# A change to a kernel

A Trainium2 kernel in Tile. Each change is traced through the code before it is run; then its result is given, and at the end why.

## The inputs

The reference program's inputs, by name, type and shape:

~~~text
x: float32 [16, 64, 64, 128]
L0_conv_wf0: float32 [128, 128]
L0_conv_uf0: float32 [128, 128]
L0_conv_bf0: float32 [128]
L0_conv_wf1: float32 [128, 128]
L0_conv_uf1: float32 [128, 128]
L0_conv_bf1: float32 [128]
L0_conv_wi: float32 [128, 128]
L0_conv_ui: float32 [128, 128]
L0_conv_bi: float32 [128]
L0_conv_wo: float32 [128, 128]
L0_conv_uo: float32 [128, 128]
L0_conv_bo: float32 [128]
L0_conv_wc: float32 [128, 128]
L0_conv_uc: float32 [128, 128]
L0_conv_bc: float32 [128]
L1_attn_gamma: float32 [128]
L1_attn_beta: float32 [128]
L1_attn_w_qkv: float32 [128, 384]
L1_attn_w_out: float32 [128, 128]
L1_attn_b_out: float32 [128]
L1_attn_conv_w: float32 [8, 1, 33, 1]
L1_ffn_W: float32 [128, 128]
L1_ffn_V: float32 [128, 128]
L1_ffn_gamma: float32 [128]
L1_ffn_beta: float32 [128]
~~~

## The kernel

This version passes the check below. Parts that the changes do not touch are left out, as marked.

~~~python
from contextlib import ExitStack
import concourse.bass as bass
import concourse.tile as tile
from concourse import bass_isa, mybir
from concourse.masks import make_identity
from concourse._compat import with_exitstack
F32 = mybir.dt.float32
AF = mybir.ActivationFunctionType
ALU = mybir.AluOpType
AX = mybir.AxisListType
PSUM = bass.MemoryType.PSUM
DRAM = bass.MemoryType.DRAM
P = 128
# ... lines 14 to 19 left out
def group_stats(nc, tc, x, ident, mhalf, gmean, grstd):
    B, D0, D1, F = x.shape
    N = D0 * D1
    K = N // P
    GS = 4
    with ExitStack() as ctx:
        cp = ctx.enter_context(tc.tile_pool(name="gs_c", bufs=1))
        ld = ctx.enter_context(tc.tile_pool(name="gs_ld", bufs=3))
        sp = ctx.enter_context(tc.tile_pool(name="gs_s", bufs=2))
# ... lines 29 to 37 left out
        mv = cp.tile([P, B, 2], F32, name="gs_mv")
# ... lines 39 to 41 left out
            st = sp.tile([P, K // 4, 6], F32, tag="st", name="gs_st")
# ... lines 43 to 59 left out
        var = cp.tile([P, B], F32, name="gs_var")
        nc.vector.tensor_copy(var, vg)
        inv_std(nc, cp, grstd, var, mhalf, "gs")
def lstm_grid(nc, tc, x, w, u, bias, ident, mhalf, gmean, grstd, t1, acc):
    B, D0, D1, F = x.shape
    C = 32
    T = P // B
    xv = x.rearrange("b i j f -> (i j) b f")
    tv = t1.rearrange("b n f -> n b f")
    with ExitStack() as ctx:
        cp = ctx.enter_context(tc.tile_pool(name="ls_c", bufs=1))
        ld = ctx.enter_context(tc.tile_pool(name="ls_ld", bufs=6))
        wk = ctx.enter_context(tc.tile_pool(name="ls_wk", bufs=3))
        sm = ctx.enter_context(tc.tile_pool(name="ls_sm", bufs=4))
        ps_z = ctx.enter_context(tc.tile_pool(name="ls_psz", bufs=5, space=PSUM))
        ps_t = ctx.enter_context(tc.tile_pool(name="ls_pst", bufs=1, space=PSUM))
# ... lines 76 to 90 left out
        for d in range(D0 + D1 - 1):
            lo, hi = max(0, d - D1 + 1), min(d, D0 - 1) + 1
            hp, hn = hs[(d + 1) % 2], hs[d % 2]
            cpv, cn = cs[(d + 1) % 2], cs[d % 2]
            for i0 in range(lo, hi, C):
                n = min(C, hi - i0)
                ncol = n * B
                tiles = [(k, i0 + k * T, min(T, hi - i0 - k * T)) for k in range(-(-n // T))]
                xt = ld.tile([P, 4, F], F32, tag="xt", name="ls_xt")
# ... lines 100 to 102 left out
                xp = ps_t.tile([P, 4 * P], F32, tag="xp", name="ls_xp")
# ... lines 104 to 106 left out
                nc.vector.tensor_tensor(
                    xn[:, :n], xp[:, :ncol].rearrange("p (c b) -> p c b", b=B),
                    gmean[:, None, :].to_broadcast([P, n, B]), ALU.subtract,
                )
                nc.gpsimd.tensor_tensor(xn[:, :n], xn[:, :n], grstd[:, None, :].to_broadcast([P, n, B]), ALU.mult)
# ... lines 112 to 118 left out
                hsum = wk.tile([P, C * B], F32, tag="hsum", name="ls_hsum")
                nc.vector.tensor_add(hsum[:, :ncol], hu, hl)
                gates = []
                for g, hin in enumerate((hu, hl, hsum[:, :ncol], hsum[:, :ncol], hsum[:, :ncol])):
                    z = ps_z.tile([P, C * B], F32, tag="z", name="ls_z")
                    nc.tensor.matmul(z[:, :ncol], wt[g], xr, start=True, stop=False)
                    nc.tensor.matmul(z[:, :ncol], ut[g], hin, start=False, stop=True)
                    a = wk.tile([P, C * B], F32, tag=f"g{g}", name=f"ls_g{g}")
                    nc.scalar.activation(a[:, :ncol], z[:, :ncol], AF.Tanh if g == 4 else AF.Sigmoid, bias=bt[g])
                    gates.append(a[:, :ncol])
                f0, f1, it, ot, cand = gates
                nc.vector.tensor_mul(f0, f0, cu)
                nc.gpsimd.tensor_mul(f1, f1, cl)
                nc.vector.tensor_mul(it, it, cand)
                nc.vector.tensor_add(f0, f0, f1)
                nc.vector.tensor_add(co, f0, it)
                nc.scalar.activation(cand, co, AF.Tanh)
                nc.vector.tensor_mul(ho, ot, cand)
# ... lines 137 to 166 stand in the diff
def double_inv_std(nc, pool, r1, r2, v2, var, mhalf, tag):
    inv_std(nc, pool, r1, var, mhalf, tag + "a")
    nc.gpsimd.tensor_mul(v2, r1, r1)
    nc.gpsimd.tensor_mul(v2, v2, var)
    inv_std(nc, pool, r2, v2, mhalf, tag + "b")
def column(nc, pool, vec, name):
    a = pool.tile([P, 1], F32, name=name)
    nc.sync.dma_start(out=a, in_=vec.rearrange("(p o) -> p o", o=1))
    return a
def head_mask(nc, pool, heads):
    mask = pool.tile([P, heads], F32, name="head_mask")
    nc.gpsimd.memset(mask, 1.0)
    dh = P // heads
    for base, sign in ((0, 1), (dh - 1, -1)):
        nc.gpsimd.affine_select(
            out=mask, in_=mask, compare_op=ALU.is_ge, fill=0.0, base=base,
# ... lines 183 to 191 stand in the diff
    return a
def landmarks(nc, tc, acc, gamma, beta, wqkv, mask, ident, ql, kl, pinvT):
    B, M = ql.shape[1:]
    H = mask.shape[1]
    NP = H // 2
    W = NP * P
    ITERS = 6
    GROUP = 4
    with ExitStack() as ctx:
        cp = ctx.enter_context(tc.tile_pool(name="lm_c", bufs=1))
        wk = ctx.enter_context(tc.tile_pool(name="lm_wk", bufs=GROUP))
        ps = ctx.enter_context(tc.tile_pool(name="lm_ps", bufs=8, space=PSUM))
        def bank():
            return ps.tile([P, NP, P], F32, tag="bank", name="lm_bank")
        gm = cp.tile([P, 1], F32, name="lm_gm")
        nc.vector.tensor_scalar(gm, gamma, 1.0 / M, None, ALU.mult)
        xl = cp.tile([P, M, B], F32, name="lm_xl")
        nc.vector.tensor_scalar(xl, acc, gm, beta, ALU.mult, ALU.add)
        step = 512 // B
        for w, (dst, scale) in enumerate(((ql, 0.25), (kl, 1.0))):
            for i in range(0, M, step):
                p = ps.tile([P, step, B], F32, tag="bank", name="lm_bank")
                nc.tensor.matmul(p, wqkv[:, w * P : (w + 1) * P], xl[:, i : i + step, :], start=True, stop=True)
                nc.scalar.activation(dst[:, :, i : i + step].rearrange("p b i -> p i b"), p, AF.Copy, scale=scale)
        eyes = []
        for v in (7.0, 15.0, 13.0):
            e = cp.tile([P, NP, P], F32, name=f"lm_eye{int(v)}")
            nc.vector.tensor_scalar(e, ident[:, None, :].to_broadcast([P, NP, P]), v, None, ALU.mult)
            eyes.append(e)
        X = cp.tile([P, B, NP, P], F32, name="lm_x")
# ... lines 222 to 224 left out
        for b in range(B):
            qm = by_head(nc, wk, ql[:, b, :], mask, "lm_qm")
            s = ps.tile([P, NP, M], F32, tag="bank", name="lm_bank")
# ... lines 228 to 246 left out
        top = cp.tile([P, 2], F32, name="lm_top")
# ... lines 248 to 264 left out
        for b0 in range(0, B, GROUP):
            bs = range(b0, min(b0 + GROUP, B))
            z, zT = {}, {}
            for b in bs:
                z[b] = wk.tile([P, NP, P], F32, tag="z", name="lm_z")
                zT[b] = wk.tile([P, NP, P], F32, tag="zT", name="lm_zT")
                nc.vector.tensor_scalar(z[b], XT[:, b], z_scale, None, ALU.mult)
                nc.vector.tensor_scalar(zT[b], X[:, b], z_scale, None, ALU.mult)
            for it in range(ITERS):
                a, xzT = {}, {}
                for b in bs:
                    a[b] = eye_minus(0, products(XT[:, b], z[b]), "a")
                    t = products(z[b], XT[:, b])
                    xzT[b] = wk.tile([P, NP, P], F32, tag="xzT", name="lm_xzT")
                    nc.scalar.copy(xzT[b], t)
                for b in bs:
                    a[b] = eye_minus(1, products(xzT[b], a[b]), "b")
                for b in bs:
                    a[b] = eye_minus(2, products(xzT[b], a[b]), "a")
                for b in bs:
                    pT = products(a[b], zT[b])
                    if it + 1 < ITERS:
                        p = products(zT[b], a[b])
                        z[b] = wk.tile([P, NP, P], F32, tag="z", name="lm_z")
                        nc.scalar.mul(z[b], p, 0.25)
                        zT[b] = wk.tile([P, NP, P], F32, tag="zT", name="lm_zT")
                        nc.scalar.mul(zT[b], pT, 0.25)
                    else:
                        zT[b] = wk.tile([P, NP, P], F32, tag="zT", name="lm_zT")
# ... lines 294 to 301 stand in the diff
        ps = ctx.enter_context(tc.tile_pool(name="cb_ps", bufs=2, space=PSUM))
        flat = dram.tile([P * (row + 1)], F32, name="cb_flat")
        zero = sp.tile([P, row + 1], F32, name="cb_zero")
        nc.vector.memset(zero, 0.0)
        nc.sync.dma_start(out=flat.rearrange("(m c) -> m c", m=P), in_=zero)
        first = P - KS // 2
        nc.sync.dma_start(
            out=flat.rearrange("(m c) -> m c", m=P)[:, :row].rearrange("m (h c) -> m h c", h=H)[:, :, first : first + KS],
            in_=conv_w.rearrange("h a k c -> (a c) h k").to_broadcast([P, H, KS]),
        )
        tm = sp.tile([P, H, 3, P], F32, name="cb_tm")
        nc.sync.dma_start(out=tm.rearrange("m h s p -> m (h s p)"), in_=flat[: P * row].rearrange("(m c) -> m c", m=P))
        for h in range(H):
            t = ps.tile([P, 3, P], F32, tag="t", name="cb_t")
            for s in range(3):
                nc.tensor.transpose(t[:, s, :], tm[:, h, s, :], ident)
            nc.vector.tensor_copy(bands[:, h], t[:, 1, :])
# ... lines 319 to 583 stand in the diff
    L = N // CH
    S = 8
    NB = L // S
    GI = 2
    FLIGHT = 4
    WARM = 12
    AGREE = 2.0 ** -18
    NG = B // GI
    W = GI * CH
    with ExitStack() as ctx:
        cp = ctx.enter_context(tc.tile_pool(name="rc_c", bufs=1))
        vT = cp.tile([P, P], F32, name="rc_vT")
        scale = cp.tile([P, 1], F32, name="rc_scale")
        shift = cp.tile([P, 1], F32, name="rc_shift")
        res = cp.tile([P, NG], F32, name="rc_res")
        with ExitStack() as fast:
            lx = fast.enter_context(tc.tile_pool(name="rc_lx", bufs=3))
            wsp = fast.enter_context(tc.tile_pool(name="rc_wsp", bufs=FLIGHT * NB))
            tp = fast.enter_context(tc.tile_pool(name="rc_tp", bufs=4))
            st = fast.enter_context(tc.tile_pool(name="rc_st", bufs=FLIGHT))
            ps_z = fast.enter_context(tc.tile_pool(name="rc_psz", bufs=4, space=PSUM))
            ps_t = fast.enter_context(tc.tile_pool(name="rc_pst", bufs=4, space=PSUM))
            v = cp.tile([P, P], F32, name="rc_v")
            nc.sync.dma_start(out=v, in_=ffn_v)
            vp = ps_t.tile([P, 4, P], F32, tag="t", name="rc_t")
            nc.tensor.transpose(vp[:, 0, :], v, ident)
            nc.vector.tensor_copy(vT, vp[:, 0, :])
            mv = cp.tile([P, 2], F32, name="rc_mv")
            nc.vector.bn_aggr(mv, wx_stats.rearrange("p c s -> p (c s)"))
# ... lines 613 to 616 left out
            class Group:
                pass
            def begin(g):
                gr = Group()
# ... lines 621 to 624 left out
                half = N // 2
                for i in range(GI):
                    for h in range(2):
# ... lines 628 to 631 left out
                        for k in reversed(range(NB)):
                            src = w[:, :, k * S : (k + 1) * S].rearrange("p c s -> p s c")
# ... lines 634 to 638 left out
                gr.a = st.tile([P, GI, CH], F32, tag="a", name="rc_a")
                gr.b = st.tile([P, GI, CH], F32, tag="b", name="rc_b")
                gr.y0 = st.tile([P, GI, CH], F32, tag="y0", name="rc_y0")
# ... lines 642 to 660 left out
            def step(gr, s):
                y = gr.ws[s // S][:, s % S]
                nc.vector.tensor_add(y, product(gr), y)
                nc.scalar.activation(y, y, AF.Sigmoid)
                gr.last = y
# ... lines 666 to 668 left out
                tt = tp.tile([P, GI, S, H], F32, tag="tt", name="rc_tt")
# ... lines 670 to 702 left out
def in_order(nc, tc, wx, t2, vT, scale, shift, ident, out):
    B, H, N = wx.shape
    SB = 512 // B
    with ExitStack() as ctx:
        cp = ctx.enter_context(tc.tile_pool(name="io_c", bufs=1))
        ld = ctx.enter_context(tc.tile_pool(name="io_ld", bufs=1))
        wk = ctx.enter_context(tc.tile_pool(name="io_wk", bufs=1))
        ps_z = ctx.enter_context(tc.tile_pool(name="io_psz", bufs=4, space=PSUM))
        ps_t = ctx.enter_context(tc.tile_pool(name="io_pst", bufs=2, space=PSUM))
        state = cp.tile([P, B], F32, name="io_state")
        nc.vector.memset(state, 0.0)
        with tc.For_i(0, N, P) as n0:
            wt = ld.tile([P, B, P], F32, tag="wt", name="io_wt")
            nc.gpsimd.dma_start(out=wt, in_=wx[:, :, bass.ds(n0, P)].rearrange("b h t -> h b t"))
            tt = ld.tile([P, B, H], F32, tag="tt", name="io_tt")
# ... lines 718 to 721 left out
            last = state
            for s in range(0, P, SB):
                z = ps_z.tile([P, SB, B], F32, tag="z", name="io_z")
                nc.tensor.matmul(z, ident, ws[:, s : s + SB, :], start=True, stop=True)
                for t in range(SB):
                    nc.tensor.matmul(z[:, t, :], vT, last, start=False, stop=True, skip_group_check=True)
                    last = ys[:, s + t, :]
                    nc.scalar.activation(last, z[:, t, :], AF.Sigmoid)
            nc.vector.tensor_copy(state, last)
            for b in range(0, B, 4):
                yp = ps_t.tile([P, 4, P], F32, tag="t", name="io_t")
                for k in range(4):
                    nc.tensor.transpose(yp[:, k, :], ys[:, :, b + k], ident)
                nc.vector.tensor_add(tt[:, b : b + 4, :], yp, tt[:, b : b + 4, :])
            nc.gpsimd.dma_start(out=out[:, bass.ds(n0, P), :].rearrange("b t f -> t b f"), in_=tt)
GATES = ("f0", "f1", "i", "o", "c")
_INS = (
    ["x"]
    + [f"L0_conv_{k}{g}" for g in GATES for k in "wub"]
    + [f"L1_attn_{k}" for k in ("gamma", "beta", "w_qkv", "w_out", "b_out", "conv_w")]
    + [f"L1_ffn_{k}" for k in ("W", "V", "gamma", "beta")]
# ... lines 743 to 745 left out
def kernel_body(ctx: ExitStack, tc: tile.TileContext, ins: dict, out: bass.AP):
    nc = tc.nc
    x = ins["x"]
    B, D0, D1, F = x.shape
    N = D0 * D1
    HEADS = ins["L1_attn_conv_w"].shape[0]
    const = ctx.enter_context(tc.tile_pool(name="const", bufs=1))
    dram = ctx.enter_context(tc.tile_pool(name="scratch", bufs=1, space=DRAM))
    ident = const.tile([P, P], F32, name="ident")
    make_identity(nc, ident)
    mhalf = const.tile([P, 32], F32, name="mhalf")
    nc.gpsimd.memset(mhalf, -0.5)
    mask = head_mask(nc, const, HEADS)
    wqkv = const.tile([P, 3 * P], F32, name="wqkv")
    nc.sync.dma_start(out=wqkv, in_=ins["L1_attn_w_qkv"])
# ... lines 761 to 767 stand in the diff
    wx_stats = const.tile([P, B * N // 512, 6], F32, name="wx_stats")
    with tc.tile_pool(name="lmk", bufs=1) as lmk:
        ql = lmk.tile([P, B, D0], F32, name="ql")
        kl = lmk.tile([P, B, D0], F32, name="kl")
        with tc.tile_pool(name="first", bufs=1) as first:
            acc = first.tile([P, D0, B], F32, name="acc")
            gmean = first.tile([P, B], F32, name="gmean")
            grstd = first.tile([P, B], F32, name="grstd")
            group_stats(nc, tc, x, ident, mhalf, gmean, grstd)
            lw = [[ins[f"L0_conv_{k}{g}"] for g in GATES] for k in "wub"]
            lstm_grid(nc, tc, x, *lw, ident, mhalf, gmean, grstd, t1, acc)
            landmarks(nc, tc, acc, gamma, beta, wqkv, mask, ident, ql, kl, pinvT)
        attention(
            nc, tc, t1, gamma, beta, wqkv, ins["L1_attn_w_out"], ins["L1_attn_b_out"], ins["L1_attn_conv_w"],
            ins["L1_ffn_W"], mask, ident, mhalf, dram, ql, kl, pinvT, t2, wx, wx_stats,
        )
    recurrence(
        nc, tc, wx, wx_stats, t2, ins["L1_ffn_V"], fgamma, fbeta, ident, mhalf, out.rearrange("b i j f -> b (i j) f")
# ... lines 786 to 798 left out
        for i, (shape, dtype) in enumerate(_OUTS)
# ... lines 800 to 804 left out
~~~

## The check

Each version is built for the chip and then run in the instruction-level simulator with its race detector on. The run must end, and the outputs must be finite and agree with the reference within bounds. A version can fail by a data race, a semaphore race, a deadlock, NaN or inf, wrong values, a read of memory that it has not written, or a refusal by the build. The simulator fills memory that was never written with NaN and refuses most reads of bytes that still belong to an earlier tile. Tile gives a tile its slot at its first write; tiles of one tag take their slots in the order in which the code first writes them, while other ready work may be reordered; a deadlock over slots is found when the kernel is built.

## Change 1, to the kernel above

~~~diff
--- before.py
+++ after.py
@@ -137,30 +137,29 @@
                 hq = ps_t.tile([P, 4, P], F32, tag="hq", name="ls_hq")
                 for k, i, c in tiles:
                     nc.tensor.transpose(hq[: c * B, k, :], ho[:, k * P : k * P + c * B], ident)
-                tt = wk.tile([P, 4, F], F32, tag="tt", name="ls_tt")
-                mv = sm.tile([P, 4, 2], F32, tag="mv", name="ls_mv")
+                tt = wk.tile([P, 4, F + 4], F32, tag="tt", name="ls_tt")
                 for k, i, c in tiles:
                     q = c * B
-                    nc.vector.tensor_add(tt[:q, k, :], hq[:q, k, :], xt[:q, k, :])
-                    s = d + (D1 - 1) * i
-                    nc.sync.dma_start(out=tv[s : s + (D1 - 1) * (c - 1) + 1 : D1 - 1], in_=tt[:q, k, :])
+                    nc.vector.tensor_add(tt[:q, k, 0:F], hq[:q, k, :], xt[:q, k, :])
                     st = sm.tile([P, 6], F32, tag="st", name="ls_st")
-                    nc.vector.bn_stats(st[:q], tt[:q, k, :])
-                    nc.vector.bn_aggr(mv[:q, k, :], st[:q])
+                    nc.vector.bn_stats(st[:q], tt[:q, k, 0:F])
+                    nc.vector.bn_aggr(tt[:q, k, F : F + 2], st[:q])
                 full = [t for t in tiles if t[2] == T]
                 parts = [(P, 0, len(full))] if full else []
                 parts += [(c * B, k, k + 1) for k, i, c in tiles if c < T]
-                r1 = sm.tile([P, 4], F32, tag="r1", name="ls_r1")
                 r2 = sm.tile([P, 4], F32, tag="r2", name="ls_r2")
                 v2 = sm.tile([P, 4], F32, tag="v2", name="ls_v2")
                 for q, k0, k1 in parts:
-                    double_inv_std(nc, sm, r1[:q, k0:k1], r2[:q, k0:k1], v2[:q, k0:k1], mv[:q, k0:k1, 1], mhalf, "ls")
-                    nc.gpsimd.tensor_mul(r2[:q, k0:k1], r2[:q, k0:k1], r1[:q, k0:k1])
+                    var, r1, r12 = (tt[:q, k0:k1, F + j] for j in (1, 2, 3))
+                    double_inv_std(nc, sm, r1, r2[:q, k0:k1], v2[:q, k0:k1], var, mhalf, "ls")
+                    nc.gpsimd.tensor_mul(r12, r2[:q, k0:k1], r1)
                 yq = ps_t.tile([P, 4 * P], F32, tag="yq", name="ls_yq")
                 for k, i, c in tiles:
                     q = c * B
                     y = wk.tile([P, F], F32, tag="y", name="ls_y")
-                    nc.vector.tensor_scalar(y[:q], tt[:q, k, :], mv[:q, k, 0:1], r2[:q, k : k + 1], ALU.subtract, ALU.mult)
+                    nc.vector.tensor_scalar(y[:q], tt[:q, k, 0:F], tt[:q, k, F : F + 1], tt[:q, k, F + 3 :], ALU.subtract, ALU.mult)
+                    s = d + (D1 - 1) * i
+                    nc.sync.dma_start(out=tv[s : s + (D1 - 1) * (c - 1) + 1 : D1 - 1], in_=tt[:q, k, :])
                     nc.tensor.transpose(yq[:, k * P : k * P + q], y[:q], ident[:q, :q])
                 ar = acc[:, i0 : i0 + n].rearrange("p c b -> p (c b)")
                 nc.vector.tensor_add(ar, ar, yq[:, :ncol])
@@ -183,9 +182,9 @@
             pattern=[[-dh * sign, heads]], channel_multiplier=sign,
         )
     return mask
-def by_head(nc, pool, src, mask, name):
+def by_head(nc, pool, src, mask, name, bufs=None):
     heads, m = mask.shape[1], src.shape[1]
-    a = pool.tile([P, heads, m], F32, tag=name, name=name)
+    a = pool.tile([P, heads, m], F32, tag=name, name=name, bufs=bufs)
     nc.gpsimd.tensor_tensor(
         a, src[:, None, :].to_broadcast([P, heads, m]), mask[:, :, None].to_broadcast([P, heads, m]), ALU.mult
     )
@@ -294,8 +293,8 @@
                         nc.scalar.mul(zT[b], pT, 0.25)
                         nc.sync.dma_start(out=pinvT[b], in_=zT[b].rearrange("p n m -> p (n m)"))
 def conv_bands(nc, tc, conv_w, dram, ident, bands, edges):
+    H, _, KS, _ = conv_w.shape
     E = edges.shape[2]
-    H, _, KS, _ = conv_w.shape
     row = H * 3 * P
     with ExitStack() as ctx:
         sp = ctx.enter_context(tc.tile_pool(name="cb_s", bufs=1))
@@ -319,265 +318,395 @@
             nc.vector.tensor_copy(edges[P - E :, h], t[P - E :, 0, 0:E])
             nc.vector.tensor_copy(edges[0:E, h], t[0:E, 2, P - E :])
 def attention(nc, tc, t1, gamma, beta, wqkv, w_out, b_out, conv_w, ffn_w, mask, ident, mhalf, dram, ql, kl, pinvT, t2, wx, wx_stats):
-    B, N, F = t1.shape
+    B, N, FW = t1.shape
+    F = P
     H = mask.shape[1]
     M = kl.shape[2]
     DH = F // H
     K = N // P
-    Q = K // 4
+    C = 4
+    Q = K // C
     NP = H // 2
-    W = NP // 2 * P
-    W2 = 2 * DH
-    E = 32
+    E = W2 = 2 * DH
+    GC = C * P
+    BF = mybir.dt.bfloat16
     with ExitStack() as ctx:
         cp = ctx.enter_context(tc.tile_pool(name="at_c", bufs=1))
         bands = cp.tile([P, H, P], F32, name="bands")
         edges = cp.tile([P, H, E], F32, name="edges")
         conv_bands(nc, tc, conv_w, dram, ident, bands, edges)
-        big = ctx.enter_context(tc.tile_pool(name="at_big", bufs=2))
-        one = ctx.enter_context(tc.tile_pool(name="at_one", bufs=1))
+        big = ctx.enter_context(tc.tile_pool(name="at_big", bufs=2 * Q - 1))
         wk = ctx.enter_context(tc.tile_pool(name="at_wk", bufs=2))
         sm = ctx.enter_context(tc.tile_pool(name="at_sm", bufs=3))
-        ps_m = ctx.enter_context(tc.tile_pool(name="at_psm", bufs=4, space=PSUM))
-        ps_t = ctx.enter_context(tc.tile_pool(name="at_pst", bufs=2, space=PSUM))
+        ps_q = ctx.enter_context(tc.tile_pool(name="at_psq", bufs=2, space=PSUM))
+        ps_s = ctx.enter_context(tc.tile_pool(name="at_pss", bufs=3, space=PSUM))
         ps_a = ctx.enter_context(tc.tile_pool(name="at_psa", bufs=1, space=PSUM))
-        def mm(shape):
-            return ps_m.tile(shape, F32, tag="mm", name="at_mm")
-        def tr():
-            return ps_t.tile([P, 4, P], F32, tag="tr", name="at_tr")
+        def quad():
+            return [ps_q.tile([P, 2, GC], F32, tag="quad", name="at_quad") for _ in range(2)]
+        def bank(shape):
+            return ps_s.tile(shape, F32, tag="bank", name="at_bank")
         wo = cp.tile([P, F], F32, name="at_wo")
         nc.sync.dma_start(out=wo, in_=w_out)
         bo = cp.tile([P, F], F32, name="at_bo")
         nc.sync.dma_start(out=bo, in_=b_out.rearrange("(o f) -> o f", o=1).to_broadcast([P, F]))
         wf = cp.tile([P, P], F32, name="at_wf")
         nc.sync.dma_start(out=wf, in_=ffn_w)
-        t = tr()
+        t = bank([P, C, P])
         nc.tensor.transpose(t[:, 0, :], wf, ident)
         wfT = cp.tile([P, P], F32, name="at_wfT")
         nc.vector.tensor_copy(wfT, t[:, 0, :])
         ones = cp.tile([P, P], F32, name="at_ones")
         nc.vector.memset(ones, 1.0)
+        ones_b = cp.tile([P, P], BF, name="at_onesb")
+        nc.vector.memset(ones_b, 1.0)
+        nth = cp.tile([P, 3], F32, name="at_nth")
+        nc.vector.tensor_reduce(nth, ident.rearrange("p (n s) -> p s n", n=NP)[:, 0:3, :], AX.X, ALU.add)
+        minus = cp.tile([P, 2, M], F32, name="at_minus")
+        nc.vector.tensor_scalar(minus, nth[:, 0:2, None].to_broadcast([P, 2, M]), -1.0, None, ALU.mult)
+        heads = cp.tile([P, 2, DH], F32, name="at_heads")
+        nc.vector.memset(heads, 0.0)
+        for j in range(2):
+            nc.vector.memset(heads[j * M : (j + 1) * M, j, :], 1.0)
         V = cp.tile([P, K, F], F32, name="at_v")
-        ga, av = [], []
+        R = cp.tile([P, K, H, DH], F32, name="at_R")
+        tops, avs = [], []
         for k in range(2):
-            a = cp.tile([P, NP, 2, DH + 1], F32, name=f"at_ga{k}")
+            a = cp.tile([P, C, P], F32, name=f"at_top{k}")
             nc.vector.memset(a, 0.0)
-            for j in range(2):
-                nc.vector.memset(a[j * M : (j + 1) * M, :, j, DH : DH + 1], 1.0)
-            ga.append(a)
+            tops.append(a)
             a = cp.tile([P, NP, 2, DH], F32, name=f"at_av{k}")
             nc.vector.memset(a, 0.0)
-            av.append(a)
+            avs.append(a)
+        def quarter(n):
+            return slice(n * W2, (n + 1) * W2)
         class Image:
+            pass
+        class Group:
             pass
         def prepare(b):
             im = Image()
             im.b = b
             im.qm = by_head(nc, wk, ql[:, b, :], mask, "at_qm").rearrange("p h m -> p (h m)")
-            im.km = by_head(nc, wk, kl[:, b, :], mask, "at_km").rearrange("p h m -> p (h m)")
+            im.km = by_head(nc, wk, kl[:, b, :], mask, "at_km", 3).rearrange("p h m -> p (h m)")
             im.PB = wk.tile([P, NP, P], F32, tag="pb", name="at_pb")
             nc.sync.dma_start(out=im.PB.rearrange("p n m -> p (n m)"), in_=pinvT[b])
-            im.T = big.tile([P, K, F], F32, tag="T", name="at_T")
-            nc.sync.dma_start(out=im.T, in_=t1[b].rearrange("(k p) f -> p k f", p=P))
-            im.mv = sm.tile([P, K, 2], F32, tag="mv", name="at_mv")
-            for k in range(K):
-                st = sm.tile([P, 6], F32, tag="st", name="at_st")
-                nc.vector.bn_stats(st, im.T[:, k, :])
-                nc.vector.bn_aggr(im.mv[:, k, :], st)
-            im.r1 = sm.tile([P, K], F32, tag="r1", name="at_r1")
-            im.r2 = sm.tile([P, K], F32, tag="r2", name="at_r2")
-            v2 = sm.tile([P, K], F32, tag="v2", name="at_v2")
-            double_inv_std(nc, sm, im.r1, im.r2, v2, im.mv[:, :, 1], mhalf, "at")
-            im.QT = big.tile([P, N], F32, tag="QT", name="at_QT")
-            im.KT = one.tile([P, N], F32, tag="KT", name="at_KT")
-            im.mxq = sm.tile([P, NP, Q], F32, tag="mxq", name="at_mxq")
+            im.mxq = sm.tile([P, NP, Q], F32, tag="mxq", name="at_mxq", bufs=2)
+            im.groups = []
             return im
-        def project(im, q):
-            T = im.T
-            cols = slice(q * 4 * P, (q + 1) * 4 * P)
-            y = wk.tile([P, 4, F], F32, tag="y", name="at_y")
-            xh = wk.tile([P, 4, F], F32, tag="xh", name="at_xh")
-            xp = tr()
-            for c in range(4):
-                k = 4 * q + c
-                nc.vector.tensor_scalar(
-                    y[:, c, :], T[:, k, :], im.mv[:, k, 0:1], im.r1[:, k : k + 1], ALU.subtract, ALU.mult
-                )
-                nc.scalar.mul(xh[:, c, :], y[:, c, :], im.r2[:, k : k + 1])
-                nc.tensor.transpose(xp[:, c, :], xh[:, c, :], ident)
-            nc.gpsimd.tensor_add(y, y, bo[:, None, :].to_broadcast([P, 4, F]))
-            nc.gpsimd.tensor_add(T[:, 4 * q : 4 * q + 4, :], T[:, 4 * q : 4 * q + 4, :], y)
-            xT = wk.tile([P, 4 * P], F32, tag="xT", name="at_xT")
-            nc.scalar.activation(xT, xp.rearrange("p c n -> p (c n)"), AF.Identity, bias=beta, scale=gamma)
-            qp = mm([P, 4 * P])
-            nc.tensor.matmul(qp, wqkv[:, 0:P], xT, start=True, stop=True)
-            nc.scalar.mul(im.QT[:, cols], qp, 0.25)
-            kp = mm([P, 4 * P])
-            nc.tensor.matmul(kp, wqkv[:, P : 2 * P], xT, start=True, stop=True)
-            nc.vector.tensor_copy(im.KT[:, cols], kp)
-            vp = mm([P, 4, F])
-            for c in range(4):
-                nc.tensor.matmul(vp[:, c], xT[:, c * P : (c + 1) * P], wqkv[:, 2 * P : 3 * P], start=True, stop=True)
-            nc.any.tensor_copy(V[:, 4 * q : 4 * q + 4, :], vp)
-            ss = [mm([P, 4 * P]) for _ in range(NP)]
-            for n in range(NP):
-                ch = slice(n * W2, (n + 1) * W2)
-                nc.tensor.matmul(ss[n], im.qm[ch, n * P : (n + 1) * P], im.KT[ch, cols], start=True, stop=True)
-            for n in range(NP):
-                nc.vector.tensor_reduce(im.mxq[:, n, q : q + 1], ss[n], AX.X, ALU.max)
+        def load(im, g):
+            gr = Group()
+            gr.im, gr.g = im, g
+            gr.tiles, gr.cols = slice(C * g, C * g + C), slice(g * GC, (g + 1) * GC)
+            gr.T = big.tile([P, C, FW], F32, tag="T", name="at_T")
+            nc.sync.dma_start(out=gr.T, in_=t1[im.b, gr.cols, :].rearrange("(k p) f -> p k f", p=P))
+            im.groups.append(gr)
+        def normalise(gr):
+            T, x = gr.T, gr.T[:, :, 0:F]
+            nb = sm.tile([P, 3, C], F32, tag="nb", name="at_nb")
+            for k, r in ((0, 3), (1, 2)):
+                nc.gpsimd.tensor_tensor(nb[:, k], T[:, :, F], T[:, :, F + r], ALU.mult)
+            nc.gpsimd.tensor_scalar(nb[:, 0:2], nb[:, 0:2], -1.0, None, ALU.mult)
+            nc.gpsimd.tensor_scalar(nb[:, 2], T[:, :, F + 2], 1.0, None, ALU.add)
+            gr.xh = wk.tile([P, C, F], F32, tag="xh", name="at_xh")
+            for c in range(C):
+                nc.scalar.activation(
+                    gr.xh[:, c, :], x[:, c, :], AF.Identity, bias=nb[:, 0, c : c + 1], scale=T[:, c, F + 3 : F + 4]
+                )
+            for c in range(C):
+                nc.gpsimd.tensor_scalar(
+                    x[:, c, :], x[:, c, :], nb[:, 2, c : c + 1], nb[:, 1, c : c + 1], ALU.mult, ALU.add
+                )
+            nc.gpsimd.tensor_tensor(x, x, bo[:, None, :].to_broadcast([P, C, F]), ALU.add)
+        def turn(gr):
+            p = bank([P, C, P])
+            for c in range(C):
+                nc.tensor.transpose(p[:, c, :], gr.xh[:, c, :], ident)
+            gr.xT = wk.tile([P, GC], F32, tag="xT", name="at_xT")
+            nc.scalar.activation(gr.xT, p.rearrange("p c n -> p (c n)"), AF.Identity, bias=beta, scale=gamma)
+        def project(gr):
+            p = bank([P, GC])
+            nc.tensor.matmul(p, wqkv[:, P : 2 * P], gr.xT, start=True, stop=True)
+            gr.KT = big.tile([P, GC], F32, tag="KT", name="at_KT", bufs=Q)
+            nc.scalar.copy(gr.KT, p)
+            p = bank([P, GC])
+            nc.tensor.matmul(p, wqkv[:, 0:P], gr.xT, start=True, stop=True)
+            gr.QT = big.tile([P, GC], F32, tag="QT", name="at_QT", bufs=2 * Q - 2)
+            nc.scalar.mul(gr.QT, p, 0.25)
+            p = bank([P, C, F])
+            for c in range(C):
+                nc.tensor.matmul(p[:, c], gr.xT[:, c * P : (c + 1) * P], wqkv[:, 2 * P : 3 * P], start=True, stop=True)
+            nc.scalar.copy(V[:, gr.tiles, :], p)
+        def greatest(gr):
+            s = quad()
+            for n in range(NP):
+                nc.tensor.matmul(
+                    s[n // 2][:, n % 2], gr.im.qm[quarter(n), n * P : (n + 1) * P], gr.KT[quarter(n)], start=True, stop=True
+                )
+            for i in range(2):
+                nc.vector.tensor_reduce(gr.im.mxq[:, 2 * i : 2 * i + 2, gr.g], s[i], AX.X, ALU.max)
         def shift(im):
             mx = sm.tile([P, NP], F32, tag="mx", name="at_mx")
             nc.vector.tensor_reduce(mx, im.mxq, AX.X, ALU.max)
-            dg = wk.tile([P, NP, P], F32, tag="dg", name="at_dg", bufs=1)
+            dg = wk.tile([P, NP, P], F32, tag="rd", name="at_dg", bufs=1)
             for n in range(NP):
                 nc.gpsimd.tensor_scalar(dg[:, n, :], ident, mx[:, n : n + 1], None, ALU.mult)
-            mp = mm([P, NP * P])
-            nc.tensor.matmul(mp, ones, dg.rearrange("p n m -> p (n m)"), start=True, stop=True)
-            im.mb = wk.tile([P, NP * P], F32, tag="mb", name="at_mb", bufs=1)
-            nc.any.tensor_copy(im.mb, mp)
+            p = bank([P, NP, P])
+            nc.tensor.matmul(p, ones, dg, start=True, stop=True)
+            part = wk.tile([P, NP, P], BF, tag="part", name="at_part", bufs=1)
+            rest = wk.tile([P, NP, P], F32, tag="dT", name="at_rest", bufs=1)
+            nc.scalar.mul(part, p, -1.0)
+            nc.vector.scalar_tensor_tensor(rest, p, -1.0, part, ALU.mult, ALU.subtract)
+            put = wk.tile([P, NP, P], F32, tag="put", name="at_put", bufs=1)
+            nc.vector.tensor_scalar(put, part, nth[:, 0:1], None, ALU.mult)
+            nc.scalar.copy(part, rest)
+            nc.vector.tensor_tensor(rest, rest, part, ALU.subtract)
+            nc.vector.scalar_tensor_tensor(put, part, nth[:, 1:2], put, ALU.mult, ALU.add)
+            im.minus = wk.tile([P, NP, P], BF, tag="minus", name="at_mx3", bufs=1)
+            nc.vector.scalar_tensor_tensor(im.minus, rest, nth[:, 2:3], put, ALU.mult, ALU.add)
             im.ap = ps_a.tile([P, 2, P], F32, tag="ap", name="at_ap")
-        def halves(lhs, rhs, k):
-            out = [mm([P, 2, W]) for _ in range(2)]
-            for c in range(2):
-                for j in range(2):
-                    rows = slice(j * M, (j + 1) * M)
+        def weigh(gr):
+            s = quad()
+            im = gr.im
+            for n in range(NP):
+                nc.tensor.matmul(
+                    s[n // 2][:, n % 2].rearrange("p (c m) -> p c m", c=C), ones_b[n * W2 : n * W2 + 3, :],
+                    im.minus[n * W2 : n * W2 + 3, n : n + 1, :].to_broadcast([3, C, P]), start=True, stop=False,
+                )
+            for c in range(C):
+                for n in range(NP):
                     nc.tensor.matmul(
-                        out[j][:, c, :], lhs[rows, (k + c) * P : (k + c + 1) * P], rhs[rows, j * W : (j + 1) * W],
-                        start=True, stop=True,
+                        s[n // 2][:, n % 2, c * P : (c + 1) * P], gr.KT[quarter(n), c * P : (c + 1) * P],
+                        im.qm[quarter(n), n * P : (n + 1) * P], start=False, stop=(c == C - 1),
                     )
-            return out
-        def values(im, k):
-            e = wk.tile([P, 2, 2, W], F32, tag="e", name="at_e", bufs=3)
-            for j, s in enumerate(halves(im.KT, im.qm, k)):
-                nc.vector.tensor_tensor(
-                    e[:, j], s, im.mb[:, None, j * W : (j + 1) * W].to_broadcast([P, 2, W]), ALU.subtract
-                )
-            nc.scalar.activation(e, e, AF.Exp)
-            for c in range(2):
+            gr.e = wk.tile([P, NP, C, P], F32, tag="e", name="at_e")
+            for i in range(2):
+                nc.scalar.activation(
+                    gr.e[:, 2 * i : 2 * i + 2].rearrange("p n c m -> p (n c m)"), s[i].rearrange("p n m -> p (n m)"), AF.Exp
+                )
+        def values(gr):
+            for c in range(C):
+                k = C * gr.g + c
                 for w in range(2):
                     for n in range(NP):
-                        ch = slice(n * W2, (n + 1) * W2)
                         nc.tensor.matmul(
-                            im.ap[ch, w], ones[:, 0:W2] if w else V[:, k + c, ch],
-                            e[:, n // 2, c, (n % 2) * P : (n % 2 + 1) * P],
-                            start=(k == 0 and c == 0 and w == 0), stop=(k + c == K - 1), skip_group_check=True,
+                            gr.im.ap[quarter(n), w], ones[:, 0:W2] if w else V[:, k, quarter(n)], gr.e[:, n, c, :],
+                            start=(k == 0 and w == 0), stop=(k == K - 1), skip_group_check=True,
                         )
-        def combine(im):
-            im.G, AV = ga[im.b % 2], av[im.b % 2]
+        def convolve(half, pair):
+            lo, hi = half * K // 2, (half + 1) * K // 2
+            cv = bank([P, 2, K // 2, DH])
+            for j in range(2):
+                h = 2 * pair + j
+                vh = V[:, :, h * DH : (h + 1) * DH]
+                nc.tensor.matmul(cv[:, j], bands[:, h, :], vh[:, lo:hi], start=True, stop=True)
+                first, last = slice(0, E), slice(P - E, P)
+                for rows, tok, d in ((last, first, -1), (first, last, 1)):
+                    a, z = max(lo, -d), min(hi, K - d)
+                    nc.tensor.matmul(
+                        cv[tok, j, a - lo : z - lo], edges[rows, h, :], vh[rows, a + d : z + d],
+                        start=False, stop=True, skip_group_check=True,
+                    )
+            nc.scalar.copy(
+                R[:, lo:hi, 2 * pair : 2 * pair + 2, :].rearrange("p k h d -> p h k d"), cv
+            )
+        def gather(im):
             asb = wk.tile([P, 2, P], F32, tag="asb", name="at_asb", bufs=1)
             nc.scalar.copy(asb, im.ap)
-            at = tr()
+            at = bank([P, C, P])
             for w in range(2):
                 nc.tensor.transpose(at[:, w, :], asb[:, w, :], ident)
+            im.AV = avs[im.b % 2]
             rs = sm.tile([P, NP], F32, tag="rs", name="at_rs")
             nc.vector.reciprocal(rs, at[:, 1, :].rearrange("p (n c) -> p n c", n=NP)[:, :, 0])
             for j in range(2):
                 rows = slice(j * M, (j + 1) * M)
                 nc.vector.tensor_tensor(
-                    AV[rows, :, j, :], at[rows, 0, :].rearrange("p (n j d) -> p n j d", n=NP, j=2)[:, :, j, :],
+                    im.AV[rows, :, j, :], at[rows, 0, :].rearrange("p (n j d) -> p n j d", n=NP, j=2)[:, :, j, :],
                     rs[rows, :, None].to_broadcast([M, NP, DH]), ALU.mult,
                 )
-            gp = mm([P, NP, 2, DH])
-            for n in range(NP):
-                nc.tensor.matmul(gp[:, n], im.PB[:, n, :], AV[:, n], start=True, stop=True)
-            nc.vector.tensor_copy(im.G[:, :, :, 0:DH], gp)
-            im.R = one.tile([P, K, H, DH], F32, tag="R", name="at_R")
-            for h in range(H):
-                cv = mm([P, K, DH])
-                vh = V[:, :, h * DH : (h + 1) * DH]
-                nc.tensor.matmul(cv, bands[:, h, :], vh, start=True, stop=True)
-                first, last = slice(0, E), slice(P - E, P)
-                for rows, fro, tok, to in ((last, slice(0, K - 1), first, slice(1, K)), (first, slice(1, K), last, slice(0, K - 1))):
+        def combine(im):
+            p = bank([P, NP, W2])
+            for n in range(NP):
+                nc.tensor.matmul(p[:, n], im.PB[:, n, :], im.AV[:, n], start=True, stop=True)
+            im.G = wk.tile([P, NP, W2], F32, tag="G", name="at_G")
+            nc.vector.tensor_copy(im.G, p)
+        def compare(gr):
+            s = quad()
+            for c in range(C):
+                for n in range(NP):
                     nc.tensor.matmul(
-                        cv[tok, to], edges[rows, h, :], vh[rows, fro], start=False, stop=True, skip_group_check=True
+                        s[n // 2][:, n % 2, c * P : (c + 1) * P], gr.QT[quarter(n), c * P : (c + 1) * P],
+                        gr.im.km[quarter(n), n * P : (n + 1) * P], start=True, stop=True,
                     )
-                nc.any.tensor_copy(im.R[:, :, h, :], cv)
-        def attend(im, q):
-            ot = wk.tile([P, 4, F], F32, tag="ot", name="at_ot")
-            for c0 in range(0, 4, 2):
-                k0 = 4 * q + c0
-                m1 = sm.tile([P, 2, 2, H // 2], F32, tag="m1", name="at_m1")
-                e = wk.tile([P, 2, 2, W], F32, tag="e", name="at_e", bufs=3)
-                for j, s in enumerate(halves(im.QT, im.km, k0)):
-                    s4 = s.rearrange("p c (h m) -> p (c h) m", m=M)
-                    mj = m1[:, j].rearrange("p c h -> p (c h)")
-                    nc.vector.tensor_reduce(mj, s4, AX.X, ALU.max)
-                    nc.vector.tensor_tensor(
-                        e[:, j].rearrange("p c (h m) -> p (c h) m", m=M), s4,
-                        mj[:, :, None].to_broadcast([P, H, M]), ALU.subtract,
-                    )
-                nc.scalar.activation(e, e, AF.Exp)
-                for c in range(2):
-                    et = tr()
-                    for n in range(NP):
-                        nc.tensor.transpose(et[:, n, :], e[:, n // 2, c, (n % 2) * P : (n % 2 + 1) * P], ident)
-                    eT = wk.tile([P, NP, P], F32, tag="eT", name="at_eT")
-                    nc.any.tensor_copy(eT, et)
-                    o = ps_a.tile([P, H, DH + 1], F32, tag="o", name="at_o")
-                    for n in range(NP):
-                        nc.tensor.matmul(o[:, 2 * n : 2 * n + 2, :], eT[:, n, :], im.G[:, n], start=True, stop=True)
-                    r = sm.tile([P, H], F32, tag="r", name="at_r")
-                    nc.vector.reciprocal(r, o[:, :, DH])
-                    oc = ot[:, c0 + c, :].rearrange("p (h d) -> p h d", h=H)
-                    nc.vector.tensor_tensor(oc, o[:, :, 0:DH], r[:, :, None].to_broadcast([P, H, DH]), ALU.mult)
-                    nc.gpsimd.tensor_add(oc, oc, im.R[:, k0 + c])
-            return im, q, ot
-        def output(im, q, ot):
-            tiles, cols = slice(4 * q, 4 * q + 4), slice(q * 4 * P, (q + 1) * 4 * P)
-            op = tr()
-            for c in range(4):
-                nc.tensor.transpose(op[:, c, :], ot[:, c, :], ident)
-            oT = wk.tile([P, 4, P], F32, tag="tT", name="at_tT", bufs=3)
-            nc.any.tensor_copy(oT, op)
-            wp = mm([P, 4, F])
-            for c in range(4):
-                nc.tensor.matmul(wp[:, c, :], oT[:, c, :], wo, start=True, stop=True)
-            u = wk.tile([P, 4, F], F32, tag="u", name="at_u")
-            nc.vector.tensor_add(u, wp, im.T[:, tiles, :])
-            nc.sync.dma_start(out=t2[im.b, cols, :].rearrange("(k p) f -> p k f", p=P), in_=u)
-            mu = sm.tile([P, 4, 2], F32, tag="mu", name="at_mu")
-            for c in range(4):
+            gr.top = tops[gr.g % 2]
+            to = gr.top.rearrange("p c (n s) -> p n c s", n=NP)
+            for n in range(NP):
+                nc.vector.tensor_reduce(
+                    to[:, n, :, 0:2], s[n // 2][:, n % 2].rearrange("p (c j m) -> p c j m", c=C, j=2), AX.X, ALU.max
+                )
+        def turn_top(gr):
+            p = bank([P, C, P])
+            for c in range(C):
+                nc.tensor.transpose(p[:, c, :], gr.top[:, c, :], ident)
+            gr.tT = wk.tile([P, GC], F32, tag="topT", name="at_topT", bufs=1)
+            nc.scalar.copy(gr.tT, p.rearrange("p c n -> p (c n)"))
+        def soften(gr):
+            s = quad()
+            m2 = minus.rearrange("p j m -> p (j m)")
+            for n in range(NP):
+                nc.tensor.matmul(s[n // 2][:, n % 2], m2[quarter(n)], gr.tT[quarter(n)], start=True, stop=False)
+            for n in range(NP):
+                nc.tensor.matmul(
+                    s[n // 2][:, n % 2], gr.im.km[quarter(n), n * P : (n + 1) * P], gr.QT[quarter(n)], start=False, stop=True
+                )
+            gr.eT = wk.tile([P, NP, GC], F32, tag="eT", name="at_eT", bufs=1)
+            for i in range(2):
+                nc.scalar.activation(
+                    gr.eT[:, 2 * i : 2 * i + 2].rearrange("p n t -> p (n t)"), s[i].rearrange("p n t -> p (n t)"), AF.Exp
+                )
+        def attend(gr):
+            den = bank([P, GC])
+            for n in range(NP):
+                nc.tensor.matmul(den[quarter(n)], heads.rearrange("p j d -> p (j d)"), gr.eT[:, n, :], start=True, stop=True)
+            o = bank([P, GC])
+            for n in range(NP):
+                nc.tensor.matmul(o[quarter(n)], gr.im.G[:, n, :], gr.eT[:, n, :], start=True, stop=True)
+            dT = wk.tile([P, GC // 32, 2, DH], F32, tag="dT", name="at_dT", bufs=1)
+            nc.vector.transpose(dT.rearrange("p t j d -> p (t j d)"), den)
+            rT = sm.tile([P, GC // 32, 2], F32, tag="rT", name="at_rT")
+            nc.vector.reciprocal(rT, dT[:, :, :, 0])
+            rd = wk.tile([P, GC], F32, tag="rd", name="at_rd", bufs=1)
+            nc.vector.transpose(rd, rT[:, :, :, None].to_broadcast([P, GC // 32, 2, DH]))
+            gr.oT = wk.tile([P, GC], F32, tag="oT", name="at_oT")
+            nc.vector.tensor_tensor(gr.oT, o, rd, ALU.mult)
+        def add_convolved(gr):
+            p = bank([P, C, P])
+            for c in range(C):
+                nc.tensor.transpose(p[:, c, :], R[:, C * gr.g + c].rearrange("p h d -> p (h d)"), ident)
+            nc.vector.tensor_tensor(gr.oT, p.rearrange("p c n -> p (c n)"), gr.oT, ALU.add)
+        def output(gr):
+            p = bank([P, C, F])
+            for c in range(C):
+                nc.tensor.matmul(p[:, c, :], gr.oT[:, c * P : (c + 1) * P], wo, start=True, stop=True)
+            u = wk.tile([P, C, F], F32, tag="u", name="at_u")
+            nc.vector.tensor_tensor(u, p, gr.T[:, :, 0:F], ALU.add)
+            nc.sync.dma_start(out=t2[gr.im.b, gr.cols, :].rearrange("(k p) f -> p k f", p=P), in_=u)
+            mu = sm.tile([P, C, 2], F32, tag="mu", name="at_mu")
+            for c in range(C):
                 st = sm.tile([P, 6], F32, tag="st", name="at_st")
                 nc.vector.bn_stats(st, u[:, c, :])
                 nc.vector.bn_aggr(mu[:, c, :], st)
-            r3 = sm.tile([P, 4], F32, tag="r3", name="at_r3")
+            r3 = sm.tile([P, C], F32, tag="r3", name="at_r3")
             inv_std(nc, sm, r3, mu[:, :, 1], mhalf, "at3")
-            zp = tr()
-            for c in range(4):
-                z = wk.tile([P, F], F32, tag="z", name="at_z", bufs=4)
-                nc.vector.tensor_scalar(z, u[:, c, :], mu[:, c, 0:1], r3[:, c : c + 1], ALU.subtract, ALU.mult)
-                nc.tensor.transpose(zp[:, c, :], z, ident)
-            zT = wk.tile([P, 4, P], F32, tag="tT", name="at_tT", bufs=3)
-            nc.any.tensor_copy(zT, zp)
-            fp = mm([P, 4 * P])
-            nc.tensor.matmul(fp, wfT, zT.rearrange("p c n -> p (c n)"), start=True, stop=True)
-            nc.vector.bn_stats(wx_stats[:, im.b * Q + q, :], fp)
-            fx = wk.tile([P, 4 * P], F32, tag="fx", name="at_fx")
-            nc.any.tensor_copy(fx, fp)
-            nc.sync.dma_start(out=wx[im.b, :, cols], in_=fx)
-        now = None
-        for b in range(B + 1):
-            following = prepare(b) if b < B else None
-            left = None
-            for q in range(Q):
-                done = attend(now, q) if now else None
-                if following:
-                    if q < Q // 2:
-                        project(following, 2 * q)
-                        project(following, 2 * q + 1)
-                    else:
-                        if q == Q // 2:
-                            shift(following)
-                        for k in range((q - Q // 2) * 8, (q - Q // 2 + 1) * 8, 2):
-                            values(following, k)
-                if left:
-                    output(*left)
-                left = done
-            if left:
-                output(*left)
-            if following:
-                combine(following)
-            now = following
+            nb = sm.tile([P, C], F32, tag="nb3", name="at_nb3")
+            nc.gpsimd.tensor_tensor(nb, mu[:, :, 0], r3, ALU.mult)
+            nc.gpsimd.tensor_scalar(nb, nb, -1.0, None, ALU.mult)
+            gr.z = wk.tile([P, C, F], F32, tag="z", name="at_z", bufs=1)
+            for c in range(C):
+                nc.scalar.activation(gr.z[:, c, :], u[:, c, :], AF.Identity, bias=nb[:, c : c + 1], scale=r3[:, c : c + 1])
+        def turn_output(gr):
+            p = bank([P, C, P])
+            for c in range(C):
+                nc.tensor.transpose(p[:, c, :], gr.z[:, c, :], ident)
+            gr.zT = wk.tile([P, GC], F32, tag="zT", name="at_zT", bufs=1)
+            nc.scalar.copy(gr.zT, p.rearrange("p c n -> p (c n)"))
+        def feed(gr):
+            p = bank([P, GC])
+            nc.tensor.matmul(p, wfT, gr.zT, start=True, stop=True)
+            nc.vector.bn_stats(wx_stats[:, gr.im.b * Q + gr.g, :], p)
+            fx = wk.tile([P, GC], F32, tag="fx", name="at_fx", bufs=1)
+            nc.scalar.copy(fx, p)
+            nc.sync.dma_start(out=wx[gr.im.b, :, gr.cols], in_=fx)
+        images = {}
+        pending = []
+        def flush():
+            while pending:
+                values(pending.pop())
+        def quads_of(q, slot):
+            order = [(4, 3), (5, 1), (5, 3), (6, 1), (6, 3), (7, 0), (7, 1), (7, 3)]
+            return order.index((q, slot)) if (q, slot) in order else None
+        def step(s):
+            b, q = divmod(s, Q)
+            nxt = images.get(b) if b < B else None
+            before = images.get(b - 1)
+            cur = before.groups[q] if before else None
+            prev = images[(s - Q - 1) // Q].groups[(s - Q - 1) % Q] if s > Q else None
+            def between(slot):
+                g = quads_of(q, slot)
+                if nxt and g is not None:
+                    weigh(nxt.groups[g])
+                flush()
+                if nxt and g is not None:
+                    pending.append(nxt.groups[g])
+            if cur:
+                compare(cur)
+            if nxt and q < Q // 2:
+                turn(nxt.groups[2 * q])
+            if prev:
+                output(prev)
+            between(0)
+            if before and q == 0:
+                gather(before)
+            if before and q < 2:
+                convolve(1, 2 * q)
+            if nxt and 0 < q <= Q // 2:
+                greatest(nxt.groups[2 * q - 1])
+                if q == Q // 2:
+                    shift(nxt)
+            if cur:
+                turn_top(cur)
+            if nxt and q < Q // 2:
+                normalise(nxt.groups[2 * q + 1])
+                project(nxt.groups[2 * q])
+            between(1)
+            if before and q == 0:
+                combine(before)
+            if before and q < 2:
+                convolve(1, 2 * q + 1)
+            if nxt and q > Q // 2:
+                convolve(0, q - Q // 2 - 1)
+            if cur:
+                soften(cur)
+            if nxt and q < Q // 2:
+                turn(nxt.groups[2 * q + 1])
+            if prev:
+                turn_output(prev)
+            between(2)
+            if nxt and q < Q // 2:
+                greatest(nxt.groups[2 * q])
+                if q + 1 < Q // 2:
+                    normalise(nxt.groups[2 * q + 2])
+                project(nxt.groups[2 * q + 1])
+            between(3)
+            if nxt and q == Q - 1:
+                convolve(0, 3)
+            if cur:
+                attend(cur)
+            if prev:
+                feed(prev)
+            if cur:
+                add_convolved(cur)
+            if q < Q // 2 - 1 and nxt:
+                for g in (2 * q + 4, 2 * q + 5):
+                    if g < Q:
+                        load(nxt, g)
+            if q == Q - 2 and b + 1 < B:
+                images[b + 1] = prepare(b + 1)
+                for g in range(2):
+                    load(images[b + 1], g)
+            if q == Q - 1 and b + 1 < B:
+                for g in range(2, 4):
+                    load(images[b + 1], g)
+                normalise(images[b + 1].groups[0])
+        with tc.manual_schedule(
+            engines={mybir.EngineType.PE, mybir.EngineType.DVE, mybir.EngineType.Activation, mybir.EngineType.Pool}
+        ):
+            images[0] = prepare(0)
+            for g in range(4):
+                load(images[0], g)
+            normalise(images[0].groups[0])
+            for s in range(Q * (B + 1) + 1):
+                step(s)
 def recurrence(nc, tc, wx, wx_stats, t2, ffn_v, gamma, beta, ident, mhalf, out):
     B, H, N = wx.shape
     CH = P
@@ -761,7 +890,7 @@
     gamma, beta, fgamma, fbeta = (
         column(nc, const, ins[f"L1_{k}"], k) for k in ("attn_gamma", "attn_beta", "ffn_gamma", "ffn_beta")
     )
-    t1 = dram.tile([B, N, F], F32, name="t1")
+    t1 = dram.tile([B, N, F + 4], F32, name="t1")
     t2 = dram.tile([B, N, F], F32, name="t2")
     wx = dram.tile([B, P, N], F32, name="wx")
     pinvT = dram.tile([B, P, HEADS // 2 * P], F32, name="pinvT")
~~~

### Trace

1. Hunks in order.
   - `lstm_grid`: tag `tt` grows to [P, 4, F + 4]. Tags `mv` and `r1` go. Mean, variance, r1 and r1·r2 land in columns F to F+3, and the store to `tv` moves after `y`.
   - `by_head`: gains `bufs`. `conv_bands`: a line swaps.
   - `attention`: new PSUM pools `quad` (2) and `bank` (3), beside `ap` (1); split tags `T`, `KT`, `QT`; new stages; `manual_schedule` on four engines.
   - `kernel_body`: `t1` becomes [B, N, F + 4].

2. Sizes. `C * B` against `4 * P` with C = 32 gives B = 16 and T = 8. Rows `j * M` for two j fill 128, so M = 64. `quads_of` lists eight entries over q = 4..7, so Q = 8, K = 32 and N = 4096. H = 8, DH = 16, NP = 4, W2 = 32.

3. Is every stored byte of `tt` written? `tensor_add` writes 0..127, `bn_aggr` writes F and F+1, `double_inv_std` writes r1 at F+2, and `tensor_mul(r12, ...)` writes F+3. The parts cover full tiles with q = 128 and a ragged tile with q = c·16, the same rows the DMA takes. The store comes after all four writers. The body of `inv_std` is left out; its output is now strided, as its variance input already was. Closed on the printed lines.

4. PSUM. `quad` is [P, 2, 512] fp32 = 4 KiB, two banks, twice: 4 banks. `bank` takes 3 and `ap` 1, total 8. Each matmul stays inside one bank, the limit the Trainium skill's PSUM page gives.

5. SBUF in bytes, rounded to 32.
   - const: 512+128+32+1536+128+3072 = 5408; ql and kl 8192; sum 13600.
   - at_c: bands and edges 5120, five [P,128] tiles 2560, ones_b 256, nth 32, minus 512, heads 128, V and R 32768, tops 4096, avs 1024 = 46496.
   - at_big: 15·2112 = 31680, KT 16384, QT 28672 = 76736.
   - at_wk: qm 4096, km 6144, pb, xh, xT, oT, u 20480, e 16384, eT 8192, rd, dT, put, topT, z, zT, fx 14336, part and minus 2048, asb 1024, G 1024 = 73728.
   - at_sm: 256+192+96+96+384+96+96+96+96 = 1408, plus the unseen `inv_std` temporaries at about 96 each.
   - Total 211968 against about 212,800. That leaves about 850, room for about eight such temporaries. Tight, yet it fits.

6. Can program order on four engines lock on `T`? Allocation number 8b+g needs number 8b+g−15 free.
   - First image: no wait.
   - g = 7 of b, loaded at the end of step 8b+1, needs (b−1, 0), whose `output` runs earlier in step 8b+1.
   - g = 0 of b+1, loaded at 8b+6, needs (b−1, 1), output at 8b+2.
   - Every release precedes its taker.

7. `QT` has 14: g = 7, projected in step 8b+3, needs (b−1, 1), softened at 8b+1. `KT` has 8: group 7 is last read by `weigh` at (7, 3), before the next projection. `km` has 3 for images b−1, b and b+1 at (b, 6). `qm` and `PB` have 2, with image b−1 finished by (b, 0). `e` has 2: `weigh` of g+1 runs while g is pending and g−1 has been consumed. No cycle.

8. Single-slot tags. `rd` and `dT` serve both `shift` and `attend`; in step q = 4 `shift` finishes in code before `attend`. `eT`, `topT`, `z`, `zT` and `fx` are produced and consumed within a step. `bank` tiles are consumed near their writer; `den` and `o` coexist in 3 slots.

9. Are V and R overwritten too early? `convolve(1, ...)` reads tiles 15..31. At q = 1 the last call precedes `project` of group 3, the writer of tiles 12..15. The last `values` of image b is flushed in `between(0)`, before `project(g0)`. `convolve(0, ...)` writes R 0..15 at q = 5..7, when `add_convolved` reads R 20..31. `convolve(1, ...)` writes R 16..31 at q = 0 and 1, first read at q = 4.

10. Accumulation bits. In `values`, `start` comes for each n at k = 0, w = 0, clearing bank and quadrant n; w = 1 then finds clear bits and overwrites. In `convolve`, j = 1 clears the bank after j = 0 is complete, so no partial sum is lost. In `attend`, the four starts lie in four quadrants. In `weigh`, the wide `start` covers 512 columns, later writes add, and the stop falls on c = 3 in each bank.

11. Maths of `shift`. `nth[:, s]` is 1 where p % 32 == s. The three bf16 parts of −max sit in rows 0, 1 and 2 of each quarter, and `ones_b` sums them back. In `soften`, `minus` has −1 in row 0 for j = 0 and row 1 for j = 1, matching columns 0:2 that `compare` fills; the rest of `top` is zero from the memset. In `attend`, the 32×32 transposes put den at token 32t+r into row r and back over 16 channels. `normalise` gives x(1+r1) − mean·r1 + bo, the old residual sum.

12. Operand legality. Pool touches only SBUF. Each DVE instruction has at most one PSUM tensor. ap, p and s are all fp32. Quarter starts are 0, 32, 64 and 96. Is `p[:, n]` at [P, 32] against `im.AV[:, n]` at [P, 2, 16] accepted? Both have 32 elements per partition in the same order; the printed lines hold no rule refusing it. The same holds for the broadcast input of `nc.vector.transpose(rd, ...)`.

13. Ends of the loop. At s = 0, `before` and `prev` are None. At s = 9, prev is image 0 group 0. At s = 128, the flush and `gather` serve image 15. At s = 136, only prev = image 15, group 7 remains. At q = 1, `normalise(groups[4])` uses a load from q = 0. Indices hold.

14. Weighing. No fault follows from the printed lines. The riskiest new access is the shared V: `convolve(1, 3)` reads tile 15, closed by its place before `project(nxt.groups[2 * q + 1])` in step q = 1. Remaining doubt lies in the roughly 1 KiB SBUF margin and the two unequal operand shapes. The forecast is a pass.

Verdict before the run: it passes the check (chance of passing: 77 in 100).

### Result

The version passed the check. It also gave the right result on a Trainium2 chip.

## Why change 1 passed

A near version deadlocked:

~~~text
DeadlockException: Deadlock detected!
Tile at_pb_25193 (needed by I-25194, InstDMACopy from kernel.py::392) is waiting for a slot of tag 'pb' of pool 'at_wk' (bufs=1); all of that tag's slots are held by at_pb_23523.
Tile at_km_25191 (needed by I-25192, InstTensorTensor from kernel.py::188) is waiting for a slot of tag 'at_km' (without tag= or offset=, a tile's tag is its name) of pool 'at_wk' (bufs=2); all of that tag's slots are held by at_km_22856, at_km_23521.
[cut]
~~~

From that version to this one:

~~~diff
--- before.py
+++ after.py
@@ -183,7 +183,7 @@
         )
     return mask
-def by_head(nc, pool, src, mask, name):
+def by_head(nc, pool, src, mask, name, bufs=None):
     heads, m = mask.shape[1], src.shape[1]
-    a = pool.tile([P, heads, m], F32, tag=name, name=name)
+    a = pool.tile([P, heads, m], F32, tag=name, name=name, bufs=bufs)
     nc.gpsimd.tensor_tensor(
         a, src[:, None, :].to_broadcast([P, heads, m]), mask[:, :, None].to_broadcast([P, heads, m]), ALU.mult
@@ -336,5 +336,5 @@
         edges = cp.tile([P, H, E], F32, name="edges")
         conv_bands(nc, tc, conv_w, dram, ident, bands, edges)
-        big = ctx.enter_context(tc.tile_pool(name="at_big", bufs=2 * Q))
+        big = ctx.enter_context(tc.tile_pool(name="at_big", bufs=2 * Q - 1))
         wk = ctx.enter_context(tc.tile_pool(name="at_wk", bufs=2))
         sm = ctx.enter_context(tc.tile_pool(name="at_sm", bufs=3))
@@ -388,6 +388,6 @@
             im.b = b
             im.qm = by_head(nc, wk, ql[:, b, :], mask, "at_qm").rearrange("p h m -> p (h m)")
-            im.km = by_head(nc, wk, kl[:, b, :], mask, "at_km").rearrange("p h m -> p (h m)")
-            im.PB = wk.tile([P, NP, P], F32, tag="pb", name="at_pb", bufs=1)
+            im.km = by_head(nc, wk, kl[:, b, :], mask, "at_km", 3).rearrange("p h m -> p (h m)")
+            im.PB = wk.tile([P, NP, P], F32, tag="pb", name="at_pb")
             nc.sync.dma_start(out=im.PB.rearrange("p n m -> p (n m)"), in_=pinvT[b])
             im.mxq = sm.tile([P, NP, Q], F32, tag="mxq", name="at_mxq", bufs=2)
@@ -448,5 +448,5 @@
             mx = sm.tile([P, NP], F32, tag="mx", name="at_mx")
             nc.vector.tensor_reduce(mx, im.mxq, AX.X, ALU.max)
-            dg = wk.tile([P, NP, P], F32, tag="dg", name="at_dg", bufs=1)
+            dg = wk.tile([P, NP, P], F32, tag="rd", name="at_dg", bufs=1)
             for n in range(NP):
                 nc.gpsimd.tensor_scalar(dg[:, n, :], ident, mx[:, n : n + 1], None, ALU.mult)
@@ -454,5 +454,5 @@
             nc.tensor.matmul(p, ones, dg, start=True, stop=True)
             part = wk.tile([P, NP, P], BF, tag="part", name="at_part", bufs=1)
-            rest = wk.tile([P, NP, P], F32, tag="dg", name="at_rest", bufs=1)
+            rest = wk.tile([P, NP, P], F32, tag="dT", name="at_rest", bufs=1)
             nc.scalar.mul(part, p, -1.0)
             nc.vector.scalar_tensor_tensor(rest, p, -1.0, part, ALU.mult, ALU.subtract)
~~~

In `step`, `prepare(b + 1)` runs at the end of q = 6 of block b. At that point image b−1 still owes `soften` of group 7 at q = 7, which reads `gr.im.km`. Image b needs its own `km` from the next step block on. Three `km` are therefore live. The argument `3` in `by_head(nc, wk, kl[:, b, :], mask, "at_km", 3)` supplies them.

The near version had two `at_km` slots, and its message shows both held, by at_km_22856 and at_km_23521, likely images b−1 and b. The code then closes a loop under `manual_schedule`. `by_head` on Pool waits for `soften`. `soften` needs the copy in `turn_top`. On Activation that copy stands behind the `gr.z` activations of `output`. These need `nb` from Pool, which is queued behind `by_head`.

`im.PB` is loaded at (b, 6) too, while `combine` reads image b's at (b+1, 0). Two are live, and the near version had `bufs=1`, held by at_pb_23523. The default of 2 covers this. Whether either tag alone would deadlock is not run.

The deciding rule, a taker must not stand in the fixed engine orders ahead of work on which its slot's release depends, comes from the code and the message.

The trace in hindsight. The forecast was right. Step 7 decided it: it counted `km` for images b−1, b and b+1 at (b, 6) and found two `PB` enough, exactly the two tags in the near version's message. It did not follow the Pool and Activation loop that a shortage would close.



Recounted: `T` with 15 slots, `QT` with 14, eight PSUM banks, and 211968 bytes against about 212,800, leaving about 850.

Steps 3 and 5 rested on the left-out body of `inv_std`, and step 12 left two operand shapes unproved. The build and the chip run settle all three: the space fits, the shapes are accepted, and the results are right.

To carry over. When a hand-ordered schedule prepares the next image early, count for each tag the images still to be read at that point in program order, and check that the slot's last reader does not depend on work queued behind the new tile's first write.
